# A change to a kernel

A Trainium2 kernel in raw Bass. Each change is traced through the code before it is run; then its result is given, and at the end why.

## The inputs

From the reference program:

~~~python
kernel_name = 'mk_vit_tower_cls_d1_tok_img512_r4_df463e'
~~~

The reference program's inputs, by name, type and shape:

~~~text
x: float32 [16, 1, 128, 128]
cls_tok: float32 [1, 1, 128]
L0_tok_W1_w: float32 [128, 256]
L0_tok_W1_b: float32 [128]
L0_tok_W1_sw: float32 [128, 256]
L0_tok_W1_sb: float32 [128]
L0_tok_W2_w: float32 [128, 256]
L0_tok_W2_b: float32 [128]
L0_tok_W2_sw: float32 [128, 256]
L0_tok_W2_sb: float32 [128]
L0_tok_W3_w: float32 [128, 128]
L0_tok_W3_b: float32 [128]
L0_tok_eps_in1: float32 [256]
L0_tok_eps_out1: float32 [128]
L0_tok_eps_in2: float32 [256]
L0_tok_eps_out2: float32 [128]
L0_attn_w_qkv: float32 [128, 384]
L0_attn_w_out: float32 [128, 128]
L0_attn_b_out: float32 [128]
L0_attn_norm_g: float32 [1, 8, 1, 1]
L0_attn_norm_b: float32 [1, 8, 1, 1]
L0_ffn_router_w: float32 [128, 8]
L0_ffn_w1: float32 [8, 128, 512]
L0_ffn_b1: float32 [8, 512]
L0_ffn_w2: float32 [8, 512, 128]
L0_ffn_b2: float32 [8, 128]
L0_ffn_gamma: float32 [8, 128]
L0_ffn_beta: float32 [8, 128]
~~~

## The kernel

This version passes the check below. Parts that the changes do not touch are left out, as marked.

~~~python
import math
from contextlib import ExitStack
import numpy as np
import concourse.bass as bass
from concourse import mybir
F32 = mybir.dt.float32
I32 = mybir.dt.int32
U32 = mybir.dt.uint32
ALU = mybir.AluOpType
ACT = mybir.ActivationFunctionType
AX = mybir.AxisListType
P = 128
IMAGES, SIDE, PATCH = 16, 128, 16
GRID = SIDE // PATCH
PATCHES = GRID * GRID
TOKENS = IMAGES * PATCHES
FEATURES = PATCH * PATCH
HALVES = FEATURES // P
TILES = TOKENS // P
CLS = TILES // 2
NT = TILES + 1
BANK = 512
CHUNKS = TOKENS // BANK
CT = TILES // CHUNKS
# ... lines 25 to 27 left out
GROUPS = 4
VW = 2 * HD + 2
GT = TILES // GROUPS
GI = IMAGES // GROUPS
EXPERTS, HIDDEN = 8, 512
FT = HIDDEN // P
CHUNK_AT = [0, CLS + 1]
ROUTED = [(0, CLS + 1), (CLS + 1, CLS + 1 + CT // 2), (CLS + 1 + CT // 2, NT)]
PARTS = len(ROUTED)
PART_AT, PART_T = [0, CLS + 1, CLS + 1 + CT // 2], [CT, CT // 2, CT // 2]
PATCH_TILE = [0, CT, CT + CT // 2]
PIECES = [(0, 2), (2, CLS + 1), (CLS + 1, CLS + 3), (CLS + 3, NT)]
PIECE_AT = [0, 2, CLS + 1, CLS + 3]
# ... lines 41 to 53 stand in the diff
BODY_COLS = [("w3T", P), ("b3", P), ("pos", P), ("ident", P), ("cls", P), ("wq", P), ("wk", P), ("wv", P),
             ("wout", P), ("bout", P), ("beta_rep", P), ("sel", NT), ("router", EXPERTS), ("mask", KEYS), ("inv_n", 1),
             ("par_scaled", 2), ("par", 2), ("g_tab", HP), ("b_tab", HP), ("b_col", 1)]
def columns(spec):
    at, found = 0, {}
    for name, width in spec:
        found[name] = (at, at + width)
        at += width
    return found, at
NOISE_AT, NOISE_W = columns(NOISE_COLS)
BODY_AT, BODY_W = columns(BODY_COLS)
def vit_tower(nc, patches, noise, body, b1, w1b1, w2, gb2, out):
    ctx = ExitStack()
    with ctx:
        def sb(name, shape, dtype=F32):
            return ctx.enter_context(nc.sbuf_tensor(name, shape, dtype))
        def sem(name):
            return ctx.enter_context(nc.semaphore(name))
        rows = nc.dram_tensor("rows", ((EXPERTS * SEG + 1) * P, ROW), F32, kind="Internal").ap()
        back = nc.dram_tensor("back", (P * K * NT, P), F32, kind="Internal").ap()
        pack = nc.dram_tensor("pack", (P, EXPERTS, PACK), F32, kind="Internal").ap()
# ... lines 75 to 88 left out
        D = sb("D", [P, GROUPS, HP, GI, PATCHES])
        SQ = sb("SQ", [P, GROUPS, HP, GI, PATCHES])
        SQ_flat = SQ[:, :, :, :, :].rearrange("p g h i k -> p (g h i k)")
        parts = SQ_flat
        g_sb = parts[:, 0 * TOKENS:1 * TOKENS]
        n_sb = parts[:, 1 * TOKENS:2 * TOKENS]
        e_sb = parts[:, 2 * TOKENS:3 * TOKENS]
        m_sb = parts[:, 3 * TOKENS:4 * TOKENS]
        pairs = sb("pairs", [P, BANK])
        inv_pair = sb("inv_pair", [P, BANK // 2])
        last_parts = sb("last_parts", [P, 4 * TOKENS])
        r_sb = last_parts[:, 0:TOKENS]
        gn_sb = last_parts[:, TOKENS:2 * TOKENS]
        gT = sb("gT", [P, TOKENS])
# ... lines 103 to 122 left out
        after = sb("after", [P, PATCHES])
# ... lines 124 to 131 left out
        mu = sb("mu", [P, GROUPS, GT * HP, 2])
        m2 = sb("m2", [P, GROUPS, GT * HP, 2])
        ss = sb("ss", [P, GROUPS, GT * HP, 2])
        sd = sb("sd", [P, GROUPS, GT * HP, 2])
        rs = sb("rs", [P, GROUPS, GT * HP, 2])
        rg = sb("rg", [P, GROUPS, GT * HP, 2])
        mg = sb("mg", [P, GROUPS, GT * HP, 2])
        cf = sb("cf", [P, GROUPS, GT * HP, 2])
        att_eps = sb("att_eps", [P, 1])
        normed = [sb(f"normed{b}", [P, GT * P]) for b in range(2)]
        shifted = [sb(f"shifted{b}", [P, GT * P]) for b in range(2)]
        mixed = [sb(f"mixed{b}", [P, GT, P]) for b in range(2)]
        oT = xT_oT[:, 0:TOKENS]
        acc = sb("acc", [P, NT, P])
        x2k = sb("x2k", [P, NT, K, ROW])
        x2 = x2k[:, :, 0, 0:P]
        x2T = last_parts[:, 2 * TOKENS:3 * TOKENS]
        x2T_cls = sb("x2T_cls", [P, 1])
        blank = sb("blank", [P, SEG, ROW])
# ... lines 151 to 157 stand in the diff
        beta_sel = sb("beta_sel", [P, NT, P])
        lg = sb("lg", [P, NT, EXPERTS])
        top = sb("top", [P, NT, 8])
        top_at = sb("top_at", [P, NT, 8], U32)
        top_atf = sb("top_atf", [P, NT, K])
        dlt = sb("dlt", [P, NT])
        ex = sb("ex", [P, NT])
        den = sb("den", [P, NT])
        hot = sb("hot", [P, K, NT, EXPERTS])
        chosen = [sb(f"chosen{c}", [P, EXPERTS, b - a]) for c, (a, b) in enumerate(ROUTED)]
        upto_tile = [sb(f"upto_tile{c}", [P, EXPERTS, b - a]) for c, (a, b) in enumerate(ROUTED)]
        place = sb("place", [P, NT, EXPERTS])
        hot_place = sb("hot_place", [P, K, NT, EXPERTS])
        place_k = sb("place_k", [P, K, NT])
        row_at = sb("row_at", [P, K, NT], U32)
        over = sb("over", [P, EXPERTS, NT])
# ... lines 174 to 183 stand in the diff
        gate = sb("gate", [P, NT, EXPERTS])
        gateT = sb("gateT", [P, P])
        moe_eps = sb("moe_eps", [P, 1])
        w2_all = sb("w2_all", [P, EXPERTS, FT, P])
# ... lines 188 to 194 stand in the diff
        LN2_TILES = [(CLS, CLS + 1)] + [(a, a + GT) for a in GROUP_AT]
        D_flat = D[:, :, :, :, :].rearrange("p g h i k -> p (g h i k)")
        packed = [(D_flat, last_parts)[b % 2][:, b // 2 * PACK:(b // 2 + 1) * PACK] for b in range(NW)]
        token_cols = SQ_flat[:, K * NT * P:(K + 1) * NT * P]
        picks = [x for x in (xT_oT[:, 0:NT * P], xn[:, :, :].rearrange("p t d -> p (t d)"), h[:, :, :].rearrange("p t d -> p (t d)"))]
        SUM_BANK = [0, 1, 4]
        back_sb = SQ_flat[:, 0:K * NT * P].rearrange("p (k t d) -> p k t d", k=K, d=P)
        xg = [sb(f"xg{b}", [P, ROW]) for b in range(SLOTS)]
        xgT = [sb(f"xgT{b}", [P, P]) for b in range(2)]
        hid = [sb(f"hid{b}", [P, FT, P]) for b in range(2)]
        xgb = [sb(f"xgb{b}", [P, P]) for b in range(3)]
        y = [sb(f"y{b}", [P, P]) for b in range(2)]
        u = [sb(f"u{b}", [P, P]) for b in range(2)]
        kTm_flat = kTm[:, :, :, :].rearrange("p i a r -> p (i a r)")
        z = [(kTm_flat, gT)[b // 16][:, b % 16 * P:(b % 16 + 1) * P] for b in range(SLOTS)]
# ... lines 210 to 232 left out
        gate_read, exp_done, mish_dve, gn_done, gT_done = (
            sem("gate_read"), sem("exp_done"), sem("mish_dve"), sem("gn_done"), sem("gT_done"))
# ... lines 235 to 243 left out
        scores_ps, D_done, squared, o_ps, sums_ps, vsum_ps = (
            sem("scores_ps"), sem("D_done"), sem("squared"), sem("o_ps"), sem("sums_ps"), sem("vsum_ps"))
# ... lines 246 to 256 left out
        count_steps, slots_done = sem("count_steps"), sem("slots_done")
# ... lines 258 to 261 left out
        packed_up, tables_set, upto_set = sem("packed_up"), sem("tables_set"), sem("upto_set")
        dispatched, cls_dispatched = sem("dispatched"), sem("cls_dispatched")
        xg_loaded = [sem(f"xg_loaded{b}") for b in range(ROW_SEMS + LOCAL)]
        pack_loaded = [sem(f"pack_loaded{b}") for b in range(NW)]
# ... lines 266 to 269 left out
            sem("u_done"), sem("z_done"))
        z_sent = sem("z_sent")
        token_cols_set, picked, picked_sums = sem("token_cols_set"), sem("picked"), sem("picked_sums")
        back_in, picks_added, first_added, both_added, stored = (
            [sem(f"back_in{n}") for n in range(len(PIECES))], sem("picks_added"), sem("first_added"), sem("both_added"), sem("stored"))
        bn1_done, bn2_done = sem("bn1_done"), sem("bn2_done")
        def noise_weights(x):
            return x.rearrange("p (s k n) -> p s k n", s=2, k=2)
        def store_stripe(queue, n, b):
            queue.dma_start(out[4 * n + b:4 * (n + 1):2, 1:KEYS, :].rearrange("t r d -> r t d"),
                            acc[PATCHES * b:PATCHES * (b + 1), PIECE_AT[n]:PIECE_AT[n] + 2, :]).then_inc(stored, 16)
        def row_sem(j):
# ... lines 282 to 287 stand in the diff
            if row_loads(j) > 1:
                queue.wait_ge(xg_loaded[row_sem(j)], 16)
            queue.dma_start(xg[j][:, :], rows.rearrange("(t p) d -> t p d", p=P)[bass.ds(tile_j, 1), :, :]
                            .rearrange("a p d -> (a p) d")).then_inc(xg_loaded[row_sem(j)], 16)
        def load_back(queue, n):
            a, b = PIECES[n]
            queue.wait_ge(z_sent, 16 * SENT)
            queue.dma_start(back_sb[:, :, a:b, :], back.rearrange("(p k t) d -> p k t d", k=K, t=NT)[:, :, a:b, :]
                            ).then_inc(back_in[n], 16)
        block = ctx.enter_context(nc.Block())
        @block.sync
        def _(sp):
            sp.dma_start(noise_sb[:, NF0:NOISE_W], noise[:, NF0:NOISE_W]).then_inc(factors_in, 16)
            for k in range(2):
                sp.dma_start(noise_weights(noise_sb[:, 0:NF0])[:, :, k, :], noise_weights(noise[:, 0:NF0])[:, :, k, :]).then_inc(noise_in[k], 16)
                sp.dma_start(xT[:, k, :, :], patches[:, k, :, :]).then_inc(patches_in[k], 16)
            sp.dma_start(body_sb[:, :], body).then_inc(body_in, 16)
            sp.dma_start(w2_all[:, :, :, :], w2).then_inc(w2_loaded, 16)
            sp.wait_ge(w2_loaded, 16)
            sp.wait_ge(blank_set, 2)
            for e in range(EXPERTS):
                sp.dma_start(rows[0:EXPERTS * SEG * P, :].rearrange("(e p r) d -> e p (r d)", e=EXPERTS, p=P)[e],
                             blank[:, :, :].rearrange("p r d -> p (r d)")).then_inc(rows_blank, 16)
            sp.dma_start(rows[EXPERTS * SEG * P:(EXPERTS * SEG + 1) * P, :], blank[:, 0, :]).then_inc(rows_blank, 16)
            sp.wait_ge(zeros_set, 1)
            sp.dma_start(back.rearrange("(p n) d -> p n d", p=P), zeros[:, :].unsqueeze(1).to_broadcast([P, K * NT, P])).then_inc(back_blank, 16)
            sp.dma_start(pack[:, :, 0:HIDDEN + FT], w1b1).then_inc(packed_up, 16)
# ... lines 315 to 320 stand in the diff
            sp.wait_ge(gate_set, 1)
            sp.wait_ge(x2_twice, 1)
            for k in range(K):
# ... lines 324 to 347 stand in the diff
                sp.wait_ge(both_added, n + 1)
                store_stripe(sp, n, 0)
                if n == 1:
                    sp.dma_start(out[:, 0:1, :].rearrange("t r d -> r t d"),
                                 acc[0:1, CLS:CLS + 1, :].to_broadcast([1, IMAGES, P])).then_inc(stored, 16)
            sp.wait_ge(stored, 16 * (2 * len(PIECES) + 1))
        @block.gpsimd
        def _(pool):
            nc.gpsimd.memset(e_base[:, :], math.e).then_inc(pow_const, 1)
            nc.gpsimd.iota(after_raw[:, :], [[1, PATCHES]], 0, -1, allow_small_or_imprecise_dtypes=True).then_inc(after_iota, 1)
            nc.gpsimd.iota(n_raw[:, :], [[0, 1]], 2, 1, allow_small_or_imprecise_dtypes=True).then_inc(after_iota, 1)
            nc.gpsimd.memset(vb[:, :, :, :], 0.0).then_inc(vb_zero, 1)
            nc.gpsimd.memset(blank[:, :, :], 0.0).then_inc(blank_set, 1)
            nc.gpsimd.iota(x2k[:, :, :, P].bitcast(U32), [[1, NT], [NT, K]], 0, K * NT).then_inc(tables_set, 1)
# ... lines 362 to 374 stand in the diff
            pool.wait_ge(blank_set, 1)
            nc.gpsimd.memset(blank[:, :, P:P + 1].bitcast(U32), SKIP).then_inc(blank_set, 1)
            pool.wait_ge(pow_const, 1)
            def dispatch(t, c):
                pool.wait_ge(row_at_done, c + 1)
                pool.wait_ge(gate_set, c + 1)
                pool.wait_ge(x2_twice, c + 1)
                for k in range(K):
                    nc.gpsimd.indirect_dma_start(
                        rows, bass.IndirectOffsetOnAxis(ap=row_at[:, k, t:t + 1], axis=0), x2k[:, t, k, :], None,
                        bounds_check=EXPERTS * SEG * P - 1, oob_is_err=False).then_inc(dispatched, 16)
            pool.wait_ge(rows_blank, 16 * (EXPERTS + 1))
            pool.wait_ge(tables_set, TABLES)
# ... lines 388 to 398 left out
            pool.wait_ge(sums_ps, GROUPS)
            nc.gpsimd.iota(token_cols, [[1, NT * P]], 0, 0, allow_small_or_imprecise_dtypes=True).then_inc(token_cols_set, 1)
            pool.wait_ge(back_blank, 16)
            def with_bias(j):
                pool.wait_ge(xg_loaded[row_sem(j)], 16 * row_loads(j))
                pool.wait_ge(pack_loaded[j % NW], 16 * (j // NW + 1))
                if j >= 3:
                    pool.wait_ge(y_done, j - 2)
                nc.gpsimd.tensor_tensor(xgb[j % 3][:, :], xg[j][:, 0:P], packed[j % NW][:, HIDDEN + FT + P:PACK],
                                        ALU.add).then_inc(xgb_done, 1)
            def send(j):
                pool.wait_ge(z_done, j + 1)
                nc.gpsimd.indirect_dma_start(
                    back, bass.IndirectOffsetOnAxis(ap=xg[j][:, P:P + 1].bitcast(U32), axis=0), z[j], None,
                    bounds_check=P * K * NT - 1, oob_is_err=False).then_inc(z_sent, 16)
            for j in range(SLOTS):
                with_bias(j)
                if 2 <= j < SENT + 2:
                    send(j - 2)
        @block.scalar
        def _(act):
# ... lines 420 to 454 left out
            act.wait_ge(tables_set, TABLES)
            nc.scalar.activation(v_rep[:, :], ones[:, :], ACT.Copy, scale=v_cls_b[:, 0:1]).then_inc(cls_done, 1)
            def copy_norm(c):
                act.wait_ge(xnT_ps, c + 2)
                act.wait_ge(neg_set, 1)
                nc.scalar.activation(xsT[:, 8 * c:8 * (c + 1), :, :],
                                     ps[:, XN_BANK[c], :].rearrange("p (i r) -> p i r", r=PATCHES).unsqueeze(2).to_broadcast([P, 8, 2, PATCHES]),
# ... lines 462 to 481 left out
            def square(g):
                act.wait_ge(D_done, g + 1)
                nc.scalar.activation(SQ[:, g, :, :, :], D[:, g, :, :, :], ACT.Square).then_inc(squared, 1)
# ... lines 485 to 535 left out
            copy_norm2(1)
            norm2_deviation(4)
            twice(1)
            nc.scalar.activation(table_scrap[:, 3:4], zeros[:, 0:1], ACT.Exp)
            exp_gates(1)
            copy_norm2(2)
            twice(2)
            act.wait_ge(body_in, 16)
            for t in range(NT):
                last = nc.scalar.activation(beta_sel[0:E1, t, :], bd("beta_rep", E1), ACT.Copy, scale=bd("sel", E1)[:, t:t + 1])
            last.then_inc(beta_sel_done, 1)
            exp_gates(2)
            nc.scalar.activation(table_scrap[:, 4:5], zeros[:, 0:1], ACT.Sqrt)
# ... lines 549 to 555 stand in the diff
                act.wait_ge(pack_loaded[j % NW], 16 * (j // NW + 1))
                if j >= 2:
                    act.wait_ge(y_ps, j - 1)
                for f in range(FT):
                    act.wait_ge(hid_ps, 2 * j + f // 2 + 1)
                    nc.scalar.activation(hid[j % 2][:, f, :], ps[:, 2 + 2 * (j % 2) + f // 2, f % 2 * P:(f % 2 + 1) * P], ACT.Relu,
                                         bias=packed[j % NW][:, HIDDEN + f:HIDDEN + f + 1]).then_inc(hid_done, 1)
            def deviation(j):
                act.wait_ge(y_var, j + 1)
                nc.scalar.activation(ysd[j % 2][:, :], ymv[j % 2][:, 1:2], ACT.Sqrt, bias=moe_eps[:, 0:1]).then_inc(y_sd, 1)
            def scaled(j):
                act.wait_ge(u_done, j + 1)
                nc.scalar.activation(z[j], u[j % 2][:, :], ACT.Copy, scale=yg[j % 2][:, 0:1]).then_inc(z_done, 1)
            for j in range(SLOTS + 2):
                if j >= 2:
                    deviation(j - 2)
                if j < SLOTS:
# ... lines 573 to 581 left out
        def _(dve):
# ... lines 583 to 590 left out
            nc.vector.scalar_tensor_tensor(out=f_abs[:, :], in0=raw, scalar=-1.0, in1=raw, op0=ALU.mult, op1=ALU.max
                                           ).then_inc(f_abs_done, 1)
            dve.wait_ge(f_parts, 2)
            nc.vector.tensor_tensor(f_noise[:, :], f_root[:, :], f_sign[:, :], ALU.mult).then_inc(f_done, 1)
            dve.wait_ge(f_done, 1)
            for k in range(2):
                dve.wait_ge(noise_in[k], 16)
                nc.vector.tensor_tensor(
                    sw_eo[:, 2 * k:2 * k + 2, :], nz("sw").rearrange("p (k n) -> p k n", n=P)[:, 2 * k:2 * k + 2, :],
                    fz("eo_row")[:, k * P:(k + 1) * P].unsqueeze(1).to_broadcast([P, 2, P]), ALU.mult
                ).then_inc(f_done, 1)
                dve.wait_ge(f_done, 2 + k)
                for half in range(2 * k, 2 * k + 2):
                    nc.vector.scalar_tensor_tensor(out=w_noisy[:, half, :], in0=sw_eo[:, half, :], scalar=fz("ei")[:, half:half + 1],
                                                   in1=nz("w")[:, half * P:(half + 1) * P], op0=ALU.mult, op1=ALU.add
                                                   ).then_inc(w_done, 1)
            nc.vector.tensor_tensor(b_noisy[:, :], nz("sb"), fz("eo_col"), ALU.mult).then_inc(f_done, 1)
            dve.wait_ge(f_done, 4)
            nc.vector.tensor_tensor(b_noisy[:, :], b_noisy[:, :], nz("b"), ALU.add).then_inc(b_done, 1)
# ... lines 610 to 612 left out
            for half in range(2):
                rows64 = slice(PATCHES * half, PATCHES * (half + 1))
                nc.vector.tensor_scalar(after[rows64, :], after_raw[rows64, :], float(-PATCHES * half), None, ALU.is_ge
                                        ).then_inc(after_set, 1)
                nc.vector.tensor_scalar(n_col[rows64, :], n_raw[rows64, :], float(-PATCHES * half), None, ALU.add
# ... lines 618 to 622 left out
            def stats(src, sem_done, n, tiles=LN_TILES):
                a, b = tiles[n]
# ... lines 625 to 630 left out
            def normalise(dst, src, sd_sem, rstd_sem, out_sem, n, tiles=LN_TILES):
                a, b = tiles[n]
# ... lines 633 to 635 left out
                for t in range(a, b):
                    nc.vector.tensor_scalar(dst[:, t, :], src[:, t, :], mv[:, t, 0:1], rstd[:, t:t + 1],
                                            ALU.subtract, ALU.mult).then_inc(out_sem, 1)
            Q = BANK // 4
            def recip_of(c):
                n, m, r = n_sb[:, c * BANK:(c + 1) * BANK], m_sb[:, c * BANK:(c + 1) * BANK], r_sb[:, c * BANK:(c + 1) * BANK]
                pair = pairs[:, :]
                nc.vector.scalar_tensor_tensor(out=pair[:, 0:2 * Q], in0=n[:, 0:2 * Q], scalar=2.0, in1=m[:, 2 * Q:4 * Q],
                                               op0=ALU.add, op1=ALU.mult).then_inc(recip_steps, 1)
                dve.wait_ge(recip_steps, 7 * c + 1)
                nc.vector.tensor_tensor(pair[:, 2 * Q:3 * Q], pair[:, 0:Q], pair[:, Q:2 * Q], ALU.mult).then_inc(recip_steps, 1)
# ... lines 647 to 649 left out
                nc.vector.tensor_tensor(inv_pair[:, 0:Q], pair[:, 3 * Q:4 * Q], pair[:, Q:2 * Q], ALU.mult
                                        ).then_inc(recip_steps, 1)
                nc.vector.tensor_tensor(inv_pair[:, Q:2 * Q], pair[:, 3 * Q:4 * Q], pair[:, 0:Q], ALU.mult
                                        ).then_inc(recip_steps, 1)
                dve.wait_ge(recip_steps, 7 * c + 5)
                nc.vector.tensor_tensor(r[:, 0:2 * Q], inv_pair[:, :], m[:, 2 * Q:4 * Q], ALU.mult
                                        ).then_inc(recip_steps, 1)
                nc.vector.scalar_tensor_tensor(out=r[:, 2 * Q:4 * Q], in0=n[:, 0:2 * Q], scalar=2.0, in1=inv_pair[:, :],
                                               op0=ALU.add, op1=ALU.mult).then_inc(recip_steps, 1)
                dve.wait_ge(recip_steps, 7 * c + 7)
            def mish_start(c):
# ... lines 661 to 665 left out
                nc.vector.scalar_tensor_tensor(out=n_sb[:, sl], in0=e_sb[:, sl], scalar=2.0, in1=e_sb[:, sl],
                                               op0=ALU.add, op1=ALU.mult).then_inc(mish_dve, 1)
                dve.wait_ge(mish_dve, 3 * c + 2)
                nc.vector.tensor_scalar(m_sb[:, last_half], n_sb[:, last_half], 2.0, None, ALU.add).then_inc(mish_dve, 1)
                dve.wait_ge(mish_dve, 3 * c + 3)
            def mish_end(c):
                sl = slice(c * BANK, (c + 1) * BANK)
                dve.wait_ge(gate_read, c + 1)
                nc.vector.tensor_tensor(gn_sb[:, sl], g_sb[:, sl], n_sb[:, sl], ALU.mult).then_inc(gn_done, 1)
                dve.wait_ge(gn_done, c + 1)
                nc.vector.tensor_tensor(gn_sb[:, sl], gn_sb[:, sl], r_sb[:, sl], ALU.mult).then_inc(gT_done, 1)
                dve.wait_ge(gT_done, 2 * c + 1)
                dve.wait_ge(inner_ps, c + 1)
                nc.vector.scalar_tensor_tensor(out=gT[:, sl], in0=ps[:, 2 * c + 1, :], scalar=b_noisy[:, 1:2],
                                               in1=gn_sb[:, sl], op0=ALU.add, op1=ALU.mult).then_inc(gT_done, 1)
            def embed(c):
                dve.wait_ge(h_ps, c + 1)
                nc.vector.tensor_tensor(h[:, CHUNK_AT[c]:CHUNK_AT[c] + CT, :],
                                        ps[:, 4 + c, :].rearrange("p (t d) -> p t d", d=P),
                                        posb[:, :].unsqueeze(1).to_broadcast([P, CT, P]), ALU.add).then_inc(h_done, 1)
                dve.wait_ge(h_done, c + 1)
                stats(h, (bn1_done, ln_stats), c + 1)
            def evict(g):
                dve.wait_ge(scores_ps, g + 1)
                dve.wait_ge(after_set, 8)
                nc.vector.tensor_tensor(
                    D[:, g, :, :, :], ps[:, 0:HP, 0:GI * PATCHES].rearrange("p h (i k) -> p h i k", k=PATCHES),
                    after[:, :].unsqueeze(1).unsqueeze(1).to_broadcast([P, HP, GI, PATCHES]), ALU.mult).then_inc(D_done, 1)
            def head_sums(g):
# ... lines 695 to 697 left out
                nc.vector.tensor_scalar(mu[:, g, :, :], sums, bd("inv_n"), None, ALU.mult).then_inc(head_steps, 1)
                dve.wait_ge(head_steps, 8 * g + 1)
                nc.vector.tensor_tensor(m2[:, g, :, :], mu[:, g, :, :], sums, ALU.mult).then_inc(head_steps, 1)
                dve.wait_ge(head_steps, 8 * g + 2)
                nc.vector.tensor_tensor(ss[:, g, :, :], squares, m2[:, g, :, :], ALU.subtract).then_inc(ss_done, 1)
            def mix(g):
                b = g % 2
                per_head = [gb_row[:, s, :].rearrange("p (h a) -> p h a", a=2).unsqueeze(1).to_broadcast([P, GT, HP, 2]) for s in range(2)]
# ... lines 706 to 710 left out
                nc.vector.tensor_tensor(tiles_of_heads(rg), tiles_of_heads(rs), per_head[0], ALU.mult).then_inc(head_steps, 1)
                dve.wait_ge(head_steps, 8 * g + 4)
                nc.vector.tensor_tensor(mg[:, g, :, :], mu[:, g, :, :], rg[:, g, :, :], ALU.mult).then_inc(head_steps, 1)
                nc.vector.tensor_tensor(
# ... lines 715 to 717 left out
                    rg[:, g, :, :].unsqueeze(3).to_broadcast([P, GT * HP, 2, HD]), ALU.mult).then_inc(head_steps, 1)
                dve.wait_ge(head_steps, 8 * g + 5)
                nc.vector.tensor_tensor(tiles_of_heads(cf), per_head[1], tiles_of_heads(mg), ALU.subtract).then_inc(head_steps, 1)
                dve.wait_ge(head_steps, 8 * g + 7)
                dve.wait_ge(vsum_ps, g + 1)
                nc.vector.tensor_tensor(
                    shifted[b][:, :].rearrange("p (n d) -> p n d", d=HD), ps[:, 6 + b, 0:GT * P].rearrange("p (n d) -> p n d", d=HD),
                    cf[:, g, :, :].rearrange("p n a -> p (n a)").unsqueeze(2).to_broadcast([P, GT * HEADS, HD]), ALU.mult
# ... lines 726 to 729 left out
                nc.vector.tensor_tensor(mixed[b][:, :, :], normed[b][:, :].rearrange("p (t d) -> p t d", d=P),
                                        shifted[b][:, :].rearrange("p (t d) -> p t d", d=P), ALU.add).then_inc(mixed_done, 1)
# ... lines 732 to 737 left out
            nc.vector.tensor_tensor(hb_cls[0:1, :], bd("cls", 1), bd("bout", 1), ALU.add).then_inc(consts_set, 1)
            heads = body_sb[:, BODY_AT["g_tab"][0]:BODY_AT["b_tab"][1]].rearrange("p (s h) -> p s h", s=2)
            for a in range(2):
                nc.vector.tensor_scalar(gb_tmp[:, :, :, a], heads, ident[:, PATCHES * a:PATCHES * a + 1], None, ALU.mult
                                        ).then_inc(head_set, 1)
            nc.vector.tensor_tensor(posb[:, :], bd("pos"), bd("b3"), ALU.add).then_inc(consts_set, 1)
# ... lines 744 to 752 left out
            nc.vector.tensor_tensor(acc[0:1, CLS, :], ps[0:1, 7, P:2 * P], hb_cls[0:1, :], ALU.add).then_inc(acc_done, 1)
            dve.wait_ge(after_set, 8)
            nc.vector.scalar_tensor_tensor(out=tab[:, :], in0=ps[:, 7, P:2 * P], scalar=n_col[:, 0:1], in1=bd("bout"),
                                           op0=ALU.mult, op1=ALU.add).then_inc(tab_set, 1)
# ... lines 757 to 763 left out
            def residual_sums(g):
                at = GROUP_AT[g]
                dve.wait_ge(proj_ps, g + 2)
                nc.vector.tensor_tensor(acc[:, at:at + GT, :], ps[:, 6 + g % 2, GT * P:2 * GT * P].rearrange("p (t d) -> p t d", d=P),
                                        h[:, at:at + GT, :], ALU.add).then_inc(acc_done, 1)
# ... lines 769 to 772 left out
            def choose(c):
# ... lines 774 to 776 left out
                dve.wait_ge(tables_set, TABLES)
# ... lines 778 to 780 left out
                if c == 0:
                    nc.vector.tensor_copy(lg[:, CLS, :], slot[:, 0:EXPERTS]).then_inc(lg_done, 1)
# ... lines 783 to 785 left out
                for t in range(a, b):
                    nc.vector.max(top[:, t, :], lg[:, t, :]).then_inc(topped, 1)
                dve.wait_ge(topped, b)
                nc.vector.tensor_tensor(dlt[:, a:b], top[:, a:b, 1], top[:, a:b, 0], ALU.subtract).then_inc(dlt_done, 1)
                for t in range(a, b):
                    nc.vector.max_index(top_at[:, t, :], top[:, t, :], lg[:, t, :]).then_inc(top_index, 1)
                dve.wait_ge(top_index, b)
                nc.vector.tensor_copy(top_atf[:, a:b, :], top_at[:, a:b, 0:K]).then_inc(top_cast, 1)
            def rank_tables(c):
# ... lines 795 to 797 left out
                for k in range(K):
                    nc.vector.tensor_tensor(hot[:, k, a:b, :], iota[:, a:b, :],
                                            top_atf[:, a:b, k:k + 1].to_broadcast([P, n, EXPERTS]), ALU.is_equal
                                            ).then_inc(hot_done, 1)
                dve.wait_ge(hot_done, [2, 5, 7][c])
                if c == 0:
                    nc.vector.tensor_scalar(hot[:, :, CLS, :], hot[:, :, CLS, :], ident[:, 0:1], None, ALU.mult).then_inc(hot_done, 1)
                    dve.wait_ge(hot_done, 3)
                nc.vector.tensor_tensor(chosen[c][:, :, :].rearrange("p e t -> p t e"), hot[:, 0, a:b, :], hot[:, 1, a:b, :], ALU.add
                                        ).then_inc(chosen_done, 1)
                dve.wait_ge(chosen_done, c + 1)
                nc.vector.tensor_tensor_scan(upto_tile[c][:, :, :].rearrange("p e t -> p (e t)"), keep[c][:, :, :].rearrange("p e t -> p (e t)"),
                                             chosen[c][:, :, :].rearrange("p e t -> p (e t)"), 0.0, ALU.mult, ALU.add
                                             ).then_inc(upto_done, 1)
            def gates(c):
                a, b = ROUTED[c]
                dve.wait_ge(exp_gate, c + 1)
                nc.vector.tensor_scalar(den[:, a:b], ex[:, a:b], 1.0, None, ALU.add).then_inc(den_done, 1)
# ... lines 816 to 818 left out
                nc.vector.tensor_tensor(x2k[:, a:b, 1, P + 1], ex[:, a:b], x2k[:, a:b, 0, P + 1], ALU.mult).then_inc(gate_set, 1)
            def places(c):
# ... lines 821 to 823 left out
                nc.vector.tensor_tensor(place[:, a:b, :], ps[:, RANK_BANK[c], 0:EXPERTS * n].rearrange("p (e t) -> p t e", t=n),
                                        seg_at[:, :].unsqueeze(1).to_broadcast([P, n, EXPERTS]), ALU.add).then_inc(place_done, 1)
                dve.wait_ge(place_done, c + 1)
                nc.vector.tensor_tensor(hot_place[:, :, a:b, :], hot[:, :, a:b, :],
                                        place[:, a:b, :].unsqueeze(1).to_broadcast([P, K, n, EXPERTS]), ALU.mult
                                        ).then_inc(place_k_done, 1)
                dve.wait_ge(place_k_done, 2 * c + 1)
                nc.vector.tensor_reduce(place_k[:, :, a:b], hot_place[:, :, a:b, :], AX.X, ALU.add).then_inc(place_k_done, 1)
                dve.wait_ge(place_k_done, 2 * c + 2)
                nc.vector.tensor_scalar(row_at[:, :, a:b], place_k[:, :, a:b], float(NOWHERE), None, ALU.add).then_inc(row_at_done, 1)
            def slot_tiles():
                def step(n):
# ... lines 836 to 864 stand in the diff
            head_sums(0)
            mix(0)
            head_sums(1)
            mix(1)
            residual_sums(0)
            normalise_group(0)
            residual_sums(1)
            normalise_group(1)
            evict(2)
            evict(3)
            choose(0)
            rank_tables(0)
# ... lines 877 to 879 left out
            gates(0)
            head_sums(3)
            mix(3)
            residual_sums(2)
            normalise_group(2)
            residual_sums(3)
            choose(1)
            normalise_group(3)
            rank_tables(1)
            gates(1)
            places(1)
            choose(2)
# ... lines 892 to 904 stand in the diff
                nc.vector.tensor_tensor(acc[:, at:at + CT, :], acc[:, at:at + CT, :],
                                        ps[:, [1, 2][c], :].rearrange("p (t d) -> p t d", d=P), ALU.add).then_inc(base_done, 1)
            nc.vector.tensor_tensor(acc[0:1, CLS, :], acc[0:1, CLS, :], ps[0:1, 5, 0:P], ALU.add).then_inc(base_done, 1)
            def turned(j):
                dve.wait_ge(xgT_ps, j + 1)
                nc.vector.tensor_copy(xgT[j % 2][:, :], ps[:, j % 2, 0:P]).then_inc(xgT_done, 1)
            def statistics(j):
                dve.wait_ge(y_ps, j + 1)
                dve.wait_ge(xgb_done, j + 1)
                nc.vector.tensor_tensor(y[j % 2][:, :], ps[:, 6 + j % 2, 0:P], xgb[j % 3][:, :], ALU.add).then_inc(y_done, 1)
                dve.wait_ge(y_done, j + 1)
                nc.vector.bn_stats(yst[j % 2][:, :], y[j % 2][:, :]).then_inc(y_stats, 1)
                dve.wait_ge(y_stats, j + 1)
                nc.vector.bn_aggr(ymv[j % 2][:, :], yst[j % 2][:, :]).then_inc(y_var, 1)
            def weighted(j):
# ... lines 920 to 922 left out
                nc.vector.scalar_tensor_tensor(out=u[j % 2][:, :], in0=y[j % 2][:, :], scalar=ymv[j % 2][:, 0:1],
                                               in1=packed[j % NW][:, HIDDEN + FT:HIDDEN + FT + P], op0=ALU.subtract, op1=ALU.mult
# ... lines 925 to 929 left out
                nc.vector.tensor_tensor(yg[j % 2][:, :], yrs[j % 2][:, :], xg[j][:, P + 1:P + 2], ALU.mult).then_inc(u_done, 1)
            def pick_rows(n):
                j = SENT + n
                dve.wait_ge(token_cols_set, 1)
                dve.wait_ge(xg_loaded[row_sem(j)], 16 * row_loads(j))
                nc.vector.tensor_scalar(picks[n], token_cols, xg[j][:, P + 2:P + 3], None, ALU.is_equal).then_inc(picked, 1)
            turned(0)
            for j in range(SLOTS + 2):
                if j + 1 < SLOTS:
# ... lines 939 to 946 left out
            for b in range(len(SUM_BANK)):
                dve.wait_ge(picked_sums, b + 1)
                lo, hi = 4 * b, min(4 * b + 4, NT)
                nc.vector.tensor_tensor(acc[:, lo:hi, :], acc[:, lo:hi, :],
                                        ps[:, SUM_BANK[b], 0:(hi - lo) * P].rearrange("p (t d) -> p t d", d=P), ALU.add
                                        ).then_inc(picks_added, 1)
            dve.wait_ge(picks_added, len(SUM_BANK))
            for n, (a, b) in enumerate(PIECES):
                dve.wait_ge(back_in[n], 16)
                nc.vector.tensor_tensor(acc[:, a:b, :], acc[:, a:b, :], back_sb[:, 0, a:b, :], ALU.add).then_inc(first_added, 1)
                dve.wait_ge(first_added, n + 1)
                nc.vector.tensor_tensor(acc[:, a:b, :], acc[:, a:b, :], back_sb[:, 1, a:b, :], ALU.add).then_inc(both_added, 1)
        @block.tensor
        def _(pe):
# ... lines 961 to 988 left out
            def class_rows():
                pe.wait_ge(cls_done, 3)
                pe.wait_ge(tables_set, TABLES)
# ... lines 992 to 995 left out
            def embed(c):
                pe.wait_ge(body_in, 16)
                pe.wait_ge(gT_done, 2 * (c + 1))
# ... lines 999 to 1013 left out
            def q_and_k(c):
                pe.wait_ge(xnT_done, c + 2)
                pe.wait_ge(*[(gT_done, 2), (D_done, 2)][c])
# ... lines 1017 to 1030 left out
            def scores(g):
                pe.wait_ge(q_done, g // 2 + 1)
                pe.wait_ge(k_done, 2 * (g // 2 + 1))
                if g == 0:
                    pe.wait_ge(gT_done, 4)
                if g == 2:
                    pe.wait_ge(v_done, 2 * GROUPS)
# ... lines 1038 to 1046 left out
            def sum_values(g):
# ... lines 1048 to 1058 left out
                mm(ps[:, 6 + g % 2, GT * P:2 * GT * P], ident, tab[:, :].unsqueeze(1).to_broadcast([P, GT, P]),
                   start=True, stop=False).then_inc(vsum_ps, 1)
            def weigh(g):
# ... lines 1062 to 1073 left out
                last.then_inc(o_ps, 1)
            def sum_squares(g):
                pe.wait_ge(squared, g + 1)
# ... lines 1077 to 1093 left out
            def turn_norm2(c):
                if c == 0:
                    pe.wait_ge(oT_done, 2)
                else:
                    pe.wait_ge(D_done, GROUPS)
# ... lines 1099 to 1113 left out
            def rank(c):
                a, b = ROUTED[c]
                pe.wait_ge(tables_set, TABLES)
                n = b - a
                to = ps[:, RANK_BANK[c], 0:EXPERTS * n]
                if c == 0:
                    pe.wait_ge(D_done, GROUPS)
                for p in range(c):
                    pe.wait_ge(upto_done, p + 1)
                    mm(to, ones[:, :], upto_tile[p][:, :, ROUTED[p][1] - ROUTED[p][0] - 1:ROUTED[p][1] - ROUTED[p][0]].to_broadcast([P, EXPERTS, n]),
# ... lines 1124 to 1178 left out
            for c in range(PARTS):
                last = mm(ps[:, COUNT_BANK, 0:EXPERTS], ones[:, :], upto_tile[c][:, :, ROUTED[c][1] - ROUTED[c][0] - 1],
                          start=(c == 0), stop=(c == PARTS - 1))
# ... lines 1182 to 1189 left out
            mm(ps[0:1, 5, 0:P], gateT[0:E1, 0:1], beta_sel[0:E1, CLS, :], start=True, stop=True).then_inc(beta_ps, 1)
            def turn_slots(j):
                pe.wait_ge(xg_loaded[row_sem(j)], 16 * row_loads(j))
                if j >= 2:
                    pe.wait_ge(xgT_done, j - 1)
                nc.tensor.transpose(ps[:, j % 2, 0:P], xg[j][:, 0:P], ident).then_inc(xgT_ps, 1)
            def first_product(j):
                pe.wait_ge(xgT_done, j + 1)
                pe.wait_ge(pack_loaded[j % NW], 16 * (j // NW + 1))
                if j >= 2:
                    pe.wait_ge(hid_done, FT * (j - 1))
                for f in range(FT):
                    last = mm(ps[:, 2 + 2 * (j % 2) + f // 2, f % 2 * P:(f % 2 + 1) * P], packed[j % NW][:, f * P:(f + 1) * P],
# ... lines 1203 to 1210 stand in the diff
                    pe.wait_ge(hid_done, FT * j + f + 1)
                    last = mm(ps[:, 6 + j % 2, 0:P], hid[j % 2][:, f, :],
# ... lines 1213 to 1219 stand in the diff
            pe.wait_ge(base_done, 3)
            turn_slots(0)
            for j in range(SLOTS + 1):
                if j + 1 < SLOTS:
                    turn_slots(j + 1)
                if j < SLOTS:
                    first_product(j)
                if j >= 1:
                    second_product(j - 1)
            pe.wait_ge(hid_done, FT * SLOTS)
            for n in range(LOCAL):
                pe.wait_ge(picked, n + 1)
                pe.wait_ge(z_done, SENT + n + 1)
                for t in range(NT):
                    last = mm(ps[:, SUM_BANK[t // 4], t % 4 * P:(t % 4 + 1) * P], picks[n][:, t * P:(t + 1) * P], z[SENT + n],
                              start=(n == 0 and t % 4 == 0),
                              stop=(n == LOCAL - 1 and (t % 4 == 3 or t == NT - 1)))
                    if n == LOCAL - 1 and (t % 4 == 3 or t == NT - 1):
                        last.then_inc(picked_sums, 1)
def constants():
# ... lines 1240 to 1246 left out
    sel = (np.arange(P)[:, None] // EXPERTS) == np.arange(TILES + 1)[None, :]
    f = np.float32
    return {"sel": sel.astype(f), "eye": np.tile(np.eye(EXPERTS, dtype=f).reshape(1, -1), (P, 1)), "pos": np.tile(pe, (2, 1)), "ident": np.eye(P, dtype=f), "mask": mask.astype(f),
            "inv_n": (1.0 / (row + 2.0))[:, None].astype(f), "par_scaled": (par * float(P) ** -0.5).astype(f),
            "par": par.astype(f), "iota": np.tile(np.arange(EXPERTS, dtype=f), (P, 1))}
def pack(spec, parts):
# ... lines 1253 to 1258 left out
def kernel(**inputs):
# ... lines 1260 to 1267 left out
    noise = pack(NOISE_COLS, {
# ... lines 1269 to 1278 left out
    body = pack(BODY_COLS, dict(
# ... lines 1280 to 1282 left out
        beta_rep=np.tile(a["L0_ffn_beta"], (TILES + 1, 1)), gamma_rows=np.tile(a["L0_ffn_gamma"], (TILES + 1, 1)),
        b2_rows=np.tile(a["L0_ffn_b2"], (TILES + 1, 1)),
# ... lines 1285 to 1302 left out
~~~

## The check

Each version is built for the chip and then run in the instruction-level simulator with its race detector on. The run must end, and the outputs must be finite and agree with the reference within bounds. A version can fail by a data race, a semaphore race, a deadlock, NaN or inf, wrong values, a read of memory that it has not written, or a refusal by the build. The simulator fills memory that was never written with NaN and refuses most reads of bytes that still belong to an earlier tile.

## Change 1, to the kernel above

~~~diff
--- before.py
+++ after.py
@@ -41,13 +41,15 @@
 K = 2
 SEG = NT
 ROW = P + 3
-SLOTS = (K * (TOKENS + 1) + EXPERTS * (P - 1)) // P
+FIXED = 5
+FREE = (K * (TOKENS + 1) + (EXPERTS - FIXED) * (P - 1)) // P
+SLOTS = FIXED + FREE
 LOCAL = 3
 SENT = SLOTS - LOCAL
 NOWHERE = 16384
 SKIP = 1 << 20
 PACK = HIDDEN + FT + 2 * P
-NW, AHEAD, FIRST_ROWS, ROW_SEMS = 10, 5, 8, 13
+NW, FIRST_ROWS, ROW_SEMS = 10, 7, 13
 LN1_EPS, LN2_EPS, ATT_EPS, MOE_EPS = 1e-5, 1e-5, 1e-8, 1e-6
 EXP_CAP = 16384.0
 NOISE_COLS = [("w", 4 * P), ("sw", 4 * P), ("ei", 4), ("eo_row", 2 * P), ("eo_col", 2), ("b", 2), ("sb", 2)]
@@ -151,7 +153,8 @@
         ones = sb("ones", [P, P])
         upto = sb("upto", [P, P])
         seg_at = sb("seg_at", [P, EXPERTS])
-        thr = sb("thr", [P, NT])
+        thr = sb("thr", [P, EXPERTS, NT])
+        seg_tiles = sb("seg_tiles", [P, EXPERTS])
         slot = sb("slot", [P, SLOTS])
         iota = sb("iota", [P, NT, EXPERTS])
         keep = [sb(f"keep{c}", [P, EXPERTS, b - a]) for c, (a, b) in enumerate(ROUTED)]
@@ -174,10 +177,10 @@
         tiles_of = sb("tiles_of", [P, EXPERTS])
         tiles_upto = sb("tiles_upto", [P, EXPERTS])
         spare = sb("spare", [P, EXPERTS])
-        past = sb("past", [P, SLOTS, EXPERTS - 1])
-        expert_f = sb("expert_f", [P, SLOTS])
-        skipped = sb("skipped", [P, SLOTS, EXPERTS - 1])
-        tile_f = sb("tile_f", [P, SLOTS])
+        past = sb("past", [P, FREE, EXPERTS - 1])
+        expert_f = sb("expert_f", [P, FREE])
+        skipped = sb("skipped", [P, FREE, EXPERTS - 1])
+        tile_f = sb("tile_f", [P, FREE])
         expert_of = sb("expert_of", [P, 32], I32)
         tile_of = sb("tile_of", [P, 32], I32)
         gate_k = sb("gate_k", [P, K, NT, EXPERTS])
@@ -188,7 +191,7 @@
         V_BANK = [6, 7, 2, 3]
         Q_BANK, K_BANK, XN_BANK = [0, 0], [1, 1], [6, 3]
         WARM, KEEP_WARM, REWARM = 16, [11, 10, 4, 8], 10
-        TABLES = 7 + PARTS
+        TABLES = 8 + PARTS
         X2_BANK, LG_BANK, RANK_BANK, COUNT_BANK, GATE_BANK = [5, 0, 4], [7, 1, 5], [2, 3, 6], 0, 7
         LN_TILES = [(CLS, CLS + 1), (0, CT), (CLS + 1, NT)]
         GROUP_AT = [CHUNK_AT[g // 2] + GT * (g % 2) for g in range(GROUPS)]
@@ -282,6 +285,9 @@
             return j if j < ROW_SEMS else j - ROW_SEMS if j < SENT else ROW_SEMS + j - SENT
         def row_loads(j):
             return 2 if ROW_SEMS <= j < SENT else 1
+        def four_values(engine, table, s, top):
+            return nc.values_load_multi_w_load_instructions(
+                table[0:1, s // 4 * 4:min(s // 4 * 4 + 4, FREE)], engines=(engine,), min_val=0, max_val=top)[1]
         def load_rows(queue, j, tile_j):
             queue.wait_ge(cls_dispatched, 16 * K)
             queue.wait_ge(dispatched, 16 * K * TILES)
@@ -315,6 +321,11 @@
             sp.dma_start(pack[:, :, HIDDEN + FT:PACK],
                          gb2.rearrange("e g d -> e (g d)").unsqueeze(0).to_broadcast([P, EXPERTS, 2 * P])).then_inc(packed_up, 16)
             sp.wait_ge(packed_up, 32)
+            sp.wait_ge(gT_done, 4)
+            sp.wait_ge(o_ps, GROUPS - 1)
+            sp.wait_ge(squared, GROUPS - 1)
+            for j in range(FIXED):
+                sp.dma_start(packed[j], pack[:, j, :]).then_inc(pack_loaded[j], 16)
             sp.wait_ge(rows_blank, 16 * (EXPERTS + 1))
             sp.wait_ge(tables_set, TABLES)
             sp.wait_ge(row_at_done, 1)
@@ -324,24 +335,34 @@
                 row_k = sp.value_load(row_at[0:1, k, CLS:CLS + 1], min_val=0, max_val=EXPERTS * SEG * P - 1)
                 sp.dma_start(rows[bass.ds(row_k, 1), :], x2k[0:1, CLS, k, :]).then_inc(cls_dispatched, 16)
             sp.wait_ge(slots_done, 2)
+            experts, tiles = {}, {}
+            def expert_at(s):
+                if s not in experts:
+                    for i, x in enumerate(four_values(mybir.EngineType.SP, expert_of, s, EXPERTS - 1)):
+                        experts[s // 4 * 4 + i] = x
+                return experts[s]
+            def tile_at(s):
+                if s not in tiles:
+                    for i, x in enumerate(four_values(mybir.EngineType.SP, tile_of, s, EXPERTS * SEG)):
+                        tiles[s // 4 * 4 + i] = x
+                return tiles[s]
             def load_pack(j):
-                expert_j = sp.value_load(expert_of[0:1, j:j + 1], min_val=0, max_val=EXPERTS - 1)
+                expert_j = expert_at(j - FIXED)
                 if j >= NW:
                     sp.wait_ge(u_done, j - NW + 1)
                 sp.dma_start(packed[j % NW], pack[:, bass.ds(expert_j, 1), :].rearrange("p a n -> p (a n)")
                              ).then_inc(pack_loaded[j % NW], 16)
-            for j in range(AHEAD):
+            for j in range(FIXED, FIRST_ROWS):
                 load_pack(j)
-            for j in range(AHEAD, SLOTS):
-                if j + FIRST_ROWS - AHEAD < SENT:
-                    tile_j = sp.value_load(tile_of[0:1, j + FIRST_ROWS - AHEAD:j + FIRST_ROWS - AHEAD + 1],
-                                           min_val=0, max_val=EXPERTS * SEG)
-                    load_rows(sp, j + FIRST_ROWS - AHEAD, tile_j)
-                if AHEAD < j <= AHEAD + LOCAL:
-                    local = SENT + j - AHEAD - 1
-                    tile_j = sp.value_load(tile_of[0:1, local:local + 1], min_val=0, max_val=EXPERTS * SEG)
-                    load_rows(sp, local, tile_j)
+            tile_at(FIRST_ROWS - FIXED)
+            sp.wait_ge(xg_loaded[row_sem(2)], 16)
+            for j in range(FIRST_ROWS, SLOTS):
+                if j < SENT:
+                    load_rows(sp, j, tile_at(j - FIXED))
                 load_pack(j)
+                if FIRST_ROWS <= j < FIRST_ROWS + LOCAL:
+                    local = SENT + j - FIRST_ROWS
+                    load_rows(sp, local, tile_at(local - FIXED))
             load_back(sp, 0)
             load_back(sp, 2)
             for n in range(len(PIECES)):
@@ -362,13 +383,16 @@
             nc.gpsimd.iota(x2k[:, :, :, P + 2], [[P, NT], [0, K]], 0, 1, allow_small_or_imprecise_dtypes=True).then_inc(tables_set, 1)
             nc.gpsimd.iota(upto[:, :], [[1, P]], 0, -1, allow_small_or_imprecise_dtypes=True).then_inc(upto_set, 1)
             nc.gpsimd.iota(seg_at[:, :], [[SEG * P, EXPERTS]], -NOWHERE, 0, allow_small_or_imprecise_dtypes=True).then_inc(tables_set, 1)
-            nc.gpsimd.iota(thr[:, :], [[P, NT]], 0, 0, allow_small_or_imprecise_dtypes=True).then_inc(tables_set, 1)
+            nc.gpsimd.iota(thr[:, :, :], [[0, EXPERTS], [P, NT]], 0, 0, allow_small_or_imprecise_dtypes=True).then_inc(upto_set, 1)
+            nc.gpsimd.memset(seg_tiles[:, 0:EXPERTS], float(SEG)).then_inc(upto_set, 1)
             nc.gpsimd.iota(slot[:, :], [[1, SLOTS]], 0, 0, allow_small_or_imprecise_dtypes=True).then_inc(tables_set, 1)
             nc.gpsimd.iota(iota[:, :, :], [[0, NT], [1, EXPERTS]], 0, 0, allow_small_or_imprecise_dtypes=True).then_inc(upto_set, 1)
             nc.gpsimd.memset(ones[:, :], 1.0).then_inc(tables_set, 1)
             for c in range(PARTS):
                 nc.gpsimd.memset(keep[c][:, :, :], 1.0).then_inc(upto_set, 1)
-            pool.wait_ge(upto_set, 2 + PARTS)
+            pool.wait_ge(upto_set, 4 + PARTS)
+            nc.gpsimd.memset(thr[:, 0:FIXED, 0:1], float(NOWHERE)).then_inc(tables_set, 1)
+            nc.gpsimd.memset(seg_tiles[:, FIXED - 1:FIXED], float(SEG - 1)).then_inc(tables_set, 1)
             nc.gpsimd.tensor_scalar(upto[:, :], upto[:, :], 0.0, -1.0, ALU.is_gt, ALU.add).then_inc(tables_set, 1)
             for c in range(PARTS):
                 nc.gpsimd.memset(keep[c][:, :, 0:1], 0.0).then_inc(tables_set, 1)
@@ -549,7 +573,7 @@
             act.wait_ge(gateT_ps, 1)
             nc.scalar.copy(gateT[0:E1, :], ps[0:E1, GATE_BANK, 0:P]).then_inc(gateT_done, 1)
             act.wait_ge(slots_done, 2)
-            first_tiles = [act.value_load(tile_of[0:1, j:j + 1], min_val=0, max_val=EXPERTS * SEG) for j in range(FIRST_ROWS)]
+            first_tiles = [j * SEG for j in range(FIXED)] + list(four_values(mybir.EngineType.Activation, tile_of, 0, EXPERTS * SEG))
             for j in range(FIRST_ROWS):
                 load_rows(act, j, first_tiles[j])
             def units(j):
@@ -836,29 +860,29 @@
                     dve.wait_ge(count_steps, n)
                 dve.wait_ge(place_ps, PARTS + 1)
                 nc.vector.tensor_tensor(over[:, :, :], ps[:, COUNT_BANK, 0:EXPERTS].unsqueeze(2).to_broadcast([P, EXPERTS, NT]),
-                                        thr[:, :].unsqueeze(1).to_broadcast([P, EXPERTS, NT]), ALU.is_gt).then_inc(count_steps, 1)
+                                        thr[:, :, :], ALU.is_gt).then_inc(count_steps, 1)
                 step(1)
                 nc.vector.tensor_reduce(tiles_of[:, :], over[:, :, :], AX.X, ALU.add).then_inc(count_steps, 1)
                 step(2)
                 nc.vector.tensor_tensor_scan(tiles_upto[:, :], ones[:, 0:EXPERTS], tiles_of[:, :], 0.0, ALU.mult, ALU.add
                                              ).then_inc(count_steps, 1)
-                nc.vector.tensor_scalar(spare[:, :], tiles_of[:, :], -1.0, float(SEG), ALU.mult, ALU.add).then_inc(count_steps, 1)
+                nc.vector.tensor_tensor(spare[:, :], seg_tiles[:, :], tiles_of[:, :], ALU.subtract).then_inc(count_steps, 1)
                 step(4)
-                nc.vector.tensor_tensor(past[:, :, :], slot[:, :].unsqueeze(2).to_broadcast([P, SLOTS, EXPERTS - 1]),
-                                        tiles_upto[:, 0:EXPERTS - 1].unsqueeze(1).to_broadcast([P, SLOTS, EXPERTS - 1]), ALU.is_ge
+                nc.vector.tensor_tensor(past[:, :, :], slot[:, 0:FREE].unsqueeze(2).to_broadcast([P, FREE, EXPERTS - 1]),
+                                        tiles_upto[:, 0:EXPERTS - 1].unsqueeze(1).to_broadcast([P, FREE, EXPERTS - 1]), ALU.is_ge
                                         ).then_inc(count_steps, 1)
                 step(5)
                 nc.vector.tensor_reduce(expert_f[:, :], past[:, :, :], AX.X, ALU.add).then_inc(count_steps, 1)
                 nc.vector.tensor_tensor(skipped[:, :, :], past[:, :, :],
-                                        spare[:, 0:EXPERTS - 1].unsqueeze(1).to_broadcast([P, SLOTS, EXPERTS - 1]), ALU.mult
+                                        spare[:, 0:EXPERTS - 1].unsqueeze(1).to_broadcast([P, FREE, EXPERTS - 1]), ALU.mult
                                         ).then_inc(count_steps, 1)
                 step(7)
-                nc.vector.tensor_copy(expert_of[:, 0:SLOTS], expert_f[:, :]).then_inc(slots_done, 1)
+                nc.vector.tensor_copy(expert_of[:, 0:FREE], expert_f[:, :]).then_inc(slots_done, 1)
                 nc.vector.tensor_reduce(tile_f[:, :], skipped[:, :, :], AX.X, ALU.add).then_inc(count_steps, 1)
                 step(8)
-                nc.vector.tensor_tensor(tile_f[:, :], tile_f[:, :], slot[:, :], ALU.add).then_inc(count_steps, 1)
+                nc.vector.tensor_tensor(tile_f[:, :], tile_f[:, :], slot[:, 1:FREE + 1], ALU.add).then_inc(count_steps, 1)
                 step(9)
-                nc.vector.tensor_scalar(tile_of[:, 0:SLOTS], tile_f[:, :], float(EXPERTS * SEG), None, ALU.min).then_inc(slots_done, 1)
+                nc.vector.tensor_scalar(tile_of[:, 0:FREE], tile_f[:, :], float(EXPERTS * SEG), None, ALU.min).then_inc(slots_done, 1)
             evict(1)
             normalise(x2, acc, ln2_sd, ln2_rstd, x2_done, 0)
             normalise(xn, h, ln_sd, ln_rstd, xn_done, 2)
@@ -892,13 +916,13 @@
             rank_tables(2)
             gates(2)
             places(2)
-            slot_tiles()
             dve.wait_ge(gate_set, PARTS)
             for k in range(K):
                 nc.vector.tensor_tensor(gate_k[:, k, :, :], hot[:, k, :, :],
                                         x2k[:, :, k, P + 1:P + 2].to_broadcast([P, NT, EXPERTS]), ALU.mult).then_inc(gate_k_done, 1)
             dve.wait_ge(gate_k_done, 2)
             nc.vector.tensor_tensor(gate[:, :, :], gate_k[:, 0, :, :], gate_k[:, 1, :, :], ALU.add).then_inc(gates_done, 1)
+            slot_tiles()
             dve.wait_ge(beta_ps, 1)
             for c in range(CHUNKS):
                 at = CHUNK_AT[c]
@@ -1203,8 +1227,15 @@
                               xgT[j % 2][:, :], start=True, stop=True)
                     if f % 2 == 1:
                         last.then_inc(hid_ps, 1)
+            w2_experts = {}
             def second_product(j):
-                expert_j = pe.value_load(expert_of[0:1, j:j + 1], min_val=0, max_val=EXPERTS - 1)
+                if j < FIXED:
+                    expert_j = j
+                else:
+                    if j not in w2_experts:
+                        for i, x in enumerate(four_values(mybir.EngineType.PE, expert_of, j - FIXED, EXPERTS - 1)):
+                            w2_experts[FIXED + (j - FIXED) // 4 * 4 + i] = x
+                    expert_j = w2_experts[j]
                 if j >= 2:
                     pe.wait_ge(y_done, j - 1)
                 for f in range(FT):
@@ -1213,7 +1244,7 @@
                               w2_all[:, bass.ds(expert_j, 1), f, :].rearrange("p a n -> p (a n)"),
                               start=(f == 0), stop=(f == FT - 1))
                 last.then_inc(y_ps, 1)
-            pe.wait_ge(dispatched, 16 * K * TILES)
+            pe.wait_ge(token_cols_set, 1)
             keep_warm(REWARM, 7)
             pe.wait_ge(slots_done, 2)
             pe.wait_ge(w2_loaded, 16)
~~~

### Trace

1. Inventory, in diff order.
 - Constants: `FIXED = 5`, `FREE`, `SLOTS`; `AHEAD` dropped; `FIRST_ROWS` 8 to 7.
 - `thr` becomes [P, EXPERTS, NT]; new `seg_tiles`; `past`, `expert_f`, `skipped`, `tile_f` shrink to FREE; `TABLES` is 8 + PARTS.
 - New helper `four_values`.
 - SP: early loads into `packed[0..4]` behind `gT_done`, `o_ps`, `squared`; cached value loads; reordered row and pack loads.
 - Pool: 3-D iota of `thr`, memsets of `seg_tiles` and `thr`, `upto_set` wait 4 + PARTS.
 - ACT: `first_tiles` part constant, part loaded.
 - DVE: `slot_tiles` arithmetic, and its call moved after the `gates_done` add.
 - PE: `second_product` expert choice; `dispatched` wait replaced by `token_cols_set`.

2. Sizes. K=2, TOKENS=1024, EXPERTS=8, P=128. Old SLOTS = 3066 // 128 = 23. New FREE = (2050 + 3·127) // 128 = 2431 // 128 = 18, SLOTS = 23, SENT = 20. Is 18 enough? A fixed expert with n ≥ 1 rows needs ceil(n/128) − 1 ≤ (n−1)/128 further tiles, an empty one needs 0, and another expert at most (n+127)/128. The sum is at most 2431/128, hence 18. SBUF bytes: thr +252, seg_tiles +32, past and skipped −140 each, expert_f and tile_f −20 each: net −36.

3. Tables. `tables_set` increments: two x2k iotas, seg_at, slot, ones, thr memset, seg_tiles memset, upto tensor_scalar, and 3 keeps: 8 + 3 = TABLES. `upto_set`: upto, thr, seg_tiles, iota, 3 keeps = 7 = `4 + PARTS`. Both are full totals. Could the thr memset overtake the thr iota across Q7 cores? `pool.wait_ge(upto_set, 4 + PARTS)` stands between, and completion on a semaphore is what the Trainium skill's GPSIMD page asks for. DVE's `choose` waits on `TABLES` before slot_tiles reads either table.

4. Slot arithmetic. `thr[:, 0:5, 0:1]` = 16384 exceeds any count (at most 1025), so `tiles_of` omits the first tile of experts 0..4. For free slot s in expert e < 5, the wanted tile is e·9 + 1 + s − upto[e−1]. The code gives (s+1) + Σ(9 − tiles_of), which matches. For e ≥ 5 the first tile is not omitted; `seg_tiles[:, 4:5]` = 8 removes the 1, giving e·9 + s − upto[e−1]. Matches. Slots past the end get expert 7 and a tile at or after 63, clamped to 72, the blank tile. Blank rows carry SKIP and gate zero, so they add nothing. `slot[:, 1:FREE + 1]` is 1:19 of 23.

5. Step counts in slot_tiles: over 1, tiles_of 2, scan 3, spare 4, past 5, expert_f 6, skipped 7, tile_f reduce 8, add 9. `step(4)` covers scan and spare; `step(7)` precedes the `expert_of` copy. Both consumers wait for `slots_done` 2. `over` has one PSUM input, since `thr` is SBUF: legal.

6. Early pack loads. PACK = 512+4+256 = 772. packed[0], [2], [4] are D_flat 0:772, 772:1544, 1544:2316; packed[1], [3] are last_parts 0:772, 772:1544. HP is not printed, but `parts` takes 4·1024 columns and D's score banks 0:HP fit with HP=4, making each D group 1024 columns; 2316 falls in group 2. Could D group 2 still be read? The ACT reader is `square(2)`, closed by `squared` ≥ 3. The PE reader is weigh, whose last matmul increments `o_ps`; three done covers groups 0..2. evict(2) precedes square(2) through `D_done`. Group 3 begins at 3072, untouched. The bodies of weigh and sum_squares are left out; sum_squares waits on `squared`, which points to SQ.

7. last_parts 0:1544 holds r_sb and gn_sb. The last reader of both is in mish_end(1), whose final instruction makes `gT_done` 4; the gn·r multiply is waited for before it. x2T begins at 2048, beyond 1544. packed[5] (1544:2316) overlaps x2T, but it is loaded only after `slots_done` 2, long after the logits. Source: `packed_up` 32 is waited before, so `pack` in DRAM has landed.

8. Could SP's new waits hang? They need gT, weigh and square up to group 2. The printed lines feeding these wait on no later SP act; rows and cls dispatches are consumed only by later load_rows. SP's CLS dispatch at most starts later. `sp.wait_ge(xg_loaded[row_sem(2)], 16)` needs ACT's load of slot 2, which needs `cls_dispatched` 32 (issued earlier on SP), `dispatched` (Pool) and `slots_done`. All precede it.

9. Load schedule. ACT issues rows 0..6: tiles 0, 9, 18, 27, 36, then `tile_of[0]`, `[1]`. SP issues rows 7..19, with locals 20, 21, 22 at j = 7, 8, 9 (s = 15, 16, 17). No slot is skipped. Rows 13..19 reuse semaphores 0..6 behind a wait of 16, all first loaded by ACT. Packs: 0..4 early, 5, 6, then 7..22. load_pack(10) waits `u_done` 1, whose slot 0 and its lookahead (DVE reaches statistics(0) and turned(3)) have rows and packs loaded. load_pack(22) waits `u_done` 13, needing around slot 15: loaded.

10. Cached values. s=0 loads 0:4, s=16 loads 16:18, so two values fill keys 16 and 17. ACT's list has 5+4 entries and uses 7. PE loads at j = 5, 9, 13, 17, 21; key 5 + (j−5)//4·4 matches. Live registers on SP reach about a dozen: a tile group, an expert group and the local groups. The old SP issued over forty single value loads and ACT held eight together. The body of the multi-load builder is not printed, so an objection there cannot be tested.

11. slot_tiles moved. DVE makes `gates_done` first; PE's gate transposes use bank 7 while `over` later reads COUNT_BANK 0. Does PE overwrite bank 0 before that? Its next printed bank-0 write is `turn_slots(0)`, after `base_done` 3, which DVE issues after slot_tiles. The beta products use banks 1, 2, 5. No circular wait: slot_tiles needs only `place_ps`.

12. PE's replaced wait. `dispatched` protected no row read on PE, since `turn_slots` waits on `xg_loaded` and load_rows itself waits on `dispatched`. `keep_warm(REWARM, 7)` writes bank 7, shared with the gate transpose that ACT copies. The last beta product reads `gateT`, which that copy writes, so PE must already have it; the wait itself is in left-out lines. `token_cols_set` is set by Pool after `sums_ps` GROUPS, with nothing depending on PE's later work.

13. Weighing. No fault follows from the printed lines. The riskiest new access is the early DMA into D and last_parts, closed by `sp.wait_ge(o_ps, GROUPS - 1)`, `squared` and `gT_done` 4. Residual risk lies in an unseen reader of D or a builder rule for the multi-load. The forecast is a pass.

Verdict before the run: it passes the check (chance of passing: 82 in 100).

### Result

The version passed the check. It also gave the right result on a Trainium2 chip.

## Why change 1 passed

A near version failed with a semaphore race:

~~~text
SemaphoreRace: PE (I-2851) waits for semaphore $200 dispatched >= 208, which can be met by Pool (I-726) (incremented it to 16), Pool (I-729) (incremented it to 32), Pool (I-735) (incremented it to 48), Pool (I-738) (incremented it to 64), Pool (I-744) (incremented it to 80), Pool (I-747) (incremented it to 96), Pool (I-753) (incremented it to 112), Pool (I-756) (incremented it to 128), Pool (I-762) (incremented it to 144), Pool (I-765) (incremented it to 160), Pool (I-771) (incremented it to 176), Pool (I-774) (incremented it to 192), Pool (I-780) (incremented it to 208) and also by Pool (I-738) (incremented it to 64), Pool (I-744) (incremented it to 80), Pool (I-747) (incremented it to 96), [cut]
~~~

From that version to this one:

~~~diff
--- before.py
+++ after.py
@@ -1245,5 +1245,5 @@
                               start=(f == 0), stop=(f == FT - 1))
                 last.then_inc(y_ps, 1)
-            pe.wait_ge(dispatched, 16 * (K * TILES - 3))
+            pe.wait_ge(token_cols_set, 1)
             keep_warm(REWARM, 7)
             pe.wait_ge(slots_done, 2)
~~~

The place that could most easily have broken is PE's start of the slot work. This version waits there with `pe.wait_ge(token_cols_set, 1)`. One printed instruction increments that semaphore, the Pool iota into `token_cols`, so only one increment can meet the wait.

The near version waited with `pe.wait_ge(dispatched, 16 * (K * TILES - 3))`, which is 16 · 13 = 208. `dispatch` raises `dispatched` by 16 for each of 2 · 8 = 16 indirect DMAs, 256 in all. Thirteen of the sixteen satisfy 208, and the code does not fix which. The message says this: `dispatched >= 208` can be met by one list of Pool increments "and also by" a second, which is cut. A wait on 256 has no such choice, because all sixteen must arrive. That is the wait the passing kernel had here, and `load_rows` still has it.

The rule, that an increment which a wait did not count must be ordered after the wait or after the increments it counted, fits the message and the check. The Trainium skill's DMA page agrees: nothing orders DMAs across the 16 engines, and DMAs in flight that share a semaphore can fill each other's count.

PE loses no data ordering. `turn_slots` waits on `xg_loaded`, and `load_rows` issues those loads only after `dispatched` reaches 256.

The trace in hindsight. The forecast was right. Step 12 decided it: `dispatched` guards no row read on PE, because the loads wait for it. It did not say that a partial count there would be a race, and step 13 put the greatest risk in the early DMA into `D` and `last_parts` instead.

Step 10 is false in "over forty single value loads". The old SP issued 23 for packs, 12 for rows, 3 for local slots and 2 for `row_k`, exactly 40. Step 5 miscounts in "Both consumers": three engines, SP, ACT and PE, read `tile_of` or `expert_of`, and each waits for `slots_done` 2.

Steps 6 and 12 rested partly on left-out lines: `HP`, the body of `weigh`, and PE's wait for `gateT`. Step 10's register count was a guess. The build accepted the multi-load, and the check found no race on the early loads; separately, the chip gave the right result.

To carry over. When a wait on a semaphore shared by several DMAs is loosened or moved, check whether its value is the full total or a partial count that different DMAs can reach. If only the timing is wanted, check that the replacement semaphore has a single increment, or that each increment the wait does not count is ordered after the wait or after those it counts, and that the data still has its own wait.
